# A change to a kernel

A Trainium2 kernel in raw Bass. Each change is traced through the code before it is run; then its result is given, and at the end why.

## The inputs

From the reference program:

~~~python
kernel_name = 'mk_rec_standalone_d1_rec_r8_7a23cd'
~~~

The reference program's inputs, by name, type and shape:

~~~text
r_dense_inputs: float32 [2048, 13]
r_sparse_inputs: int32 [2048, 26]
L0_rec_emb_tables: float32 [26, 12500, 64]
L0_rec_bot_W0: float32 [13, 512]
L0_rec_bot_b0: float32 [512]
L0_rec_bot_g0: float32 [512]
L0_rec_bot_beta0: float32 [512]
L0_rec_bot_W1: float32 [512, 256]
L0_rec_bot_b1: float32 [256]
L0_rec_bot_g1: float32 [256]
L0_rec_bot_beta1: float32 [256]
L0_rec_bot_W2: float32 [256, 64]
L0_rec_bot_b2: float32 [64]
L0_rec_bot_g2: float32 [64]
L0_rec_bot_beta2: float32 [64]
L0_rec_top_W0: float32 [415, 512]
L0_rec_top_b0: float32 [512]
L0_rec_top_g0: float32 [512]
L0_rec_top_beta0: float32 [512]
L0_rec_top_W1: float32 [512, 256]
L0_rec_top_b1: float32 [256]
L0_rec_top_g1: float32 [256]
L0_rec_top_beta1: float32 [256]
L0_rec_top_W2: float32 [256, 1]
L0_rec_top_b2: float32 [1]
L0_rec_top_g2: float32 [1]
L0_rec_top_beta2: float32 [1]
~~~

## The kernel

This version passes the check below. Lines that stand in the diff are not repeated here, as marked.

~~~python
from contextlib import ExitStack
import concourse.bass as bass
from concourse import mybir
F32 = mybir.dt.float32
I32 = mybir.dt.int32
U32 = mybir.dt.uint32
ALU = mybir.AluOpType
ACT = mybir.ActivationFunctionType
P = 128
B = 2048
NF = 26
V = NF + 1
D = 64
VOCAB = 12500
DENSE = 13
H0, H1 = 512, 256
K0, K1 = H0 // P, H1 // P
EPS = 1e-5
QUAD = 32
NQ = P // QUAD
# ... lines 21 to 27 stand in the diff
RX = UNIT // NQ
ZM = NF
CHUNK = 512
CHUNKS = B // CHUNK
CU = CHUNK // UNIT
PW = NF
PARAMS = {}
for _net in ("bot", "top"):
    for _layer, _w in ((0, K0), (1, K1), (2, 1)):
        for _what in ("b", "g", "beta"):
            PARAMS[_net, _what, _layer] = (sum(w for _, w in PARAMS.values()), _w)
PARAMS["top", "W", 2] = (sum(w for _, w in PARAMS.values()), K1)
NPARAM = sum(w for _, w in PARAMS.values())
def group_pairs(g):
    return range(g * GROUP, min((g + 1) * GROUP, TP))
def quadrant_columns(q):
    return min(ZC, NF - ZC * q)
def rec_program(nc, idx, table, dense_t, params, identity, bw0, bw1, bw2, tw0x, twx, tw1, out):
    ctx = ExitStack()
    with ctx:
        def sb(name, shape, dt=F32):
            return ctx.enter_context(nc.sbuf_tensor(name, shape, dt))
        def ps(name, shape):
            return ctx.enter_context(nc.psum_tensor(name, shape, F32))
        def sem(name):
            return ctx.enter_context(nc.semaphore(name))
        idx_raw = sb("idx_raw", [P, PARTS * PW], I32)
        idx_neg = sb("idx_neg", [P, PARTS * PW])
        idx_wrapped = sb("idx_wrapped", [P, PARTS * PW])
        idx_clamped = sb("idx_clamped", [P, (PARTS + SLOTS) * PW])
# ... lines 58 to 65 stand in the diff
        hidden1 = sb("hidden1", [P, K1, B])
        dense_sb = sb("dense_sb", [DENSE, B])
        par = sb("par", [P, NPARAM])
        ident = sb("ident", [P, P])
        bw0_sb = sb("bw0_sb", [DENSE, H0])
        w1_sb = {"bot": sb("bw1_sb", [P, K0, H1]), "top": sb("tw1_sb", [P, K0, H1])}
        w1_scaled = sb("w1_scaled", [P, K0, H1])
        bw2_sb = sb("bw2_sb", [P, K1, 2 * D])
        w2_scaled = sb("w2_scaled", [P, K1, 2 * D])
        tw0_sb = sb("tw0_sb", [P, ZC, H0])
        twx_sb = sb("twx_sb", [P, H0])
        stats = {("bot", 0): sb("stats_b0", [P, K0, CHUNKS, 6]), ("bot", 1): sb("stats_b1", [P, K1, CHUNKS, 6]),
                 ("bot", 2): sb("stats_b2", [P, 1, CHUNKS, 6]), ("top", 0): sb("stats_t0", [P, K0, PARTS, 6]),
                 ("top", 1): sb("stats_t1", [P, K1, CHUNKS, 6])}
        norm = {key: sb("norm_%s%d" % key, [P, 10, K0]) for key in
                [(n, l) for n in ("bot", "top") for l in range(3)]}
        moments = {key: sb("moments_%s%d" % key, [P, K0, 2]) for key in stats}
        bias1 = {"bot": sb("bias1_bot", [P, K1]), "top": sb("bias1_top", [P, K1])}
        bias2 = {"bot": sb("bias2_bot", [P, 1]), "top": sb("bias2_top", [P, 1])}
# ... lines 85 to 90 stand in the diff
        neg_mean = sb("neg_mean", [P, 1])
        logit_sq = sb("logit_sq", [P, CHUNK])
# ... lines 93 to 102 stand in the diff
        bw1_loaded = sem("bw1_loaded")
        ident_loaded = sem("ident_loaded")
        top_loaded = sem("top_loaded")
        base_ready = sem("base_ready")
        idx_step = sem("idx_step")
        cleared = sem("cleared")
        consts_ready = sem("consts_ready")
# ... lines 110 to 115 stand in the diff
        z_started = sem("z_started")
        z_done = sem("z_done")
        z_taken_v = sem("z_taken_v")
        z_taken_a = sem("z_taken_a")
# ... lines 120 to 130 stand in the diff
        scaled_a = {k: sem("scaled_a_%s%d" % k) for k in (("bot", 0), ("top", 0))}
        fold_done = {k: sem("fold_done_%s%d" % k) for k in scaled_v}
        bias_ready = {k: sem("bias_ready_%s%d" % k) for k in scaled_v}
        x_ready = sem("x_ready")
        logits_done = sem("logits_done")
        logit_summed = sem("logit_summed")
        mean_ready = sem("mean_ready")
        sq_summed = sem("sq_summed")
        mean_done = sem("mean_done")
        sqmean_done = sem("sqmean_done")
        prob_ready = sem("prob_ready")
        stored = sem("stored")
        def p_col(net, what, layer):
            at, width = PARAMS[net, what, layer]
# ... lines 145 to 159 stand in the diff
        @block.sync
        def _(sp):
            sp.dma_start(idx_raw[:, :], idx).then_inc(idx_loaded, 16)
            sp.dma_start(dense_sb[:, :], dense_t).then_inc(bottom_loaded, 16)
            sp.dma_start(bw0_sb[:, :], bw0).then_inc(bottom_loaded, 16)
            sp.dma_start(par[:, :], params).then_inc(bottom_loaded, 16)
            sp.dma_start(w1_sb["bot"][:, :, :], bw1.rearrange("(k p) n -> p k n", p=P)).then_inc(bw1_loaded, 16)
            for dup in range(2):
                sp.dma_start(bw2_sb[:, :, dup * D:(dup + 1) * D],
                             bw2.rearrange("(k p) n -> p k n", p=P)).then_inc(bw1_loaded, 16)
            sp.dma_start(ident[:, :], identity).then_inc(ident_loaded, 16)
            sp.dma_start(tw0_sb[:, :, :], tw0x).then_inc(top_loaded, 16)
            sp.dma_start(twx_sb[:, :], twx).then_inc(top_loaded, 16)
            sp.dma_start(w1_sb["top"][:, :, :], tw1.rearrange("(k p) n -> p k n", p=P)).then_inc(top_loaded, 16)
            sp.wait_ge(prob_ready, 1)
            sp.dma_start(out, prob[0:P:QUAD, :, :].rearrange("p a b -> p (a b)")).then_inc(stored, 16)
            sp.wait_ge(stored, 16)
        @block.gpsimd
        def _(pool):
# ... lines 179 to 185 stand in the diff
                    for k in range(TP):
                        for h in range(2):
                            col = 2 * k + h
                            pool.indirect_dma_start(
# ... lines 190 to 195 stand in the diff
                if k >= len(out_bank):
                    pe.wait_ge(relu_done[net, layer], k - len(out_bank) + 1)
                return out_bank[k % len(out_bank)]
            def fold_shift(net, weights, layer, width):
                pe.wait_ge(coef_ready[net, layer], 1)
                shift = norm[net, layer][:, 9, :]
                kn = layer_width(net, layer)
                for o in range(width):
                    for k in range(kn):
                        mm = nc.tensor.matmul(small[:, o:o + 1], weights[:, k, o * P:(o + 1) * P],
                                              shift[:, k:k + 1], start=(k == 0), stop=(k == kn - 1))
                mm.then_inc(fold_done[net, layer], 1)
            def layer1(net):
                fold_shift(net, w1_sb[net], 0, K1)
                pe.wait_ge(scaled_v[net, 0], 1)
                pe.wait_ge(scaled_a[net, 0], 1)
                for ch in range(CHUNKS):
                    for o in range(K1):
                        bank = layer_out(net, 1, ch * K1 + o)
                        for k in range(K0):
                            mm = nc.tensor.matmul(bank, w1_scaled[:, k, o * P:(o + 1) * P],
                                                  hidden0[:, k, ch * CHUNK:(ch + 1) * CHUNK],
                                                  start=(k == 0), stop=(k == K0 - 1))
                        mm.then_inc(mm_done[net, 1], 1)
            pe.wait_ge(bottom_loaded, 48)
            for ch in range(CHUNKS):
                for o in range(K0):
                    bank = layer_out("bot", 0, ch * K0 + o)
                    nc.tensor.matmul(bank, bw0_sb[:, o * P:(o + 1) * P], dense_sb[:, ch * CHUNK:(ch + 1) * CHUNK],
                                     start=True, stop=True).then_inc(mm_done["bot", 0], 1)
            pe.wait_ge(bw1_loaded, 48)
            pe.wait_ge(relu_done["bot", 0], CHUNKS * K0)
            layer1("bot")
            pe.wait_ge(bias_ready["bot", 0], 1)
            fold_shift("bot", bw2_sb, 1, 1)
            pe.wait_ge(scaled_v["bot", 1], 1)
            pe.wait_ge(relu_done["bot", 1], CHUNKS * K1)
            for ch in range(CHUNKS):
                bank = layer_out("bot", 2, ch)
                for k in range(K1):
                    mm = nc.tensor.matmul(bank, w2_scaled[:, k, :], hidden1[:, k, ch * CHUNK:(ch + 1) * CHUNK],
                                          start=(k == 0), stop=(k == K1 - 1))
                mm.then_inc(mm_done["bot", 2], 1)
            pe.wait_ge(bias_ready["bot", 1], 1)
# ... lines 240 to 246 stand in the diff
                        pairs = group_pairs(g)
                        pe.wait_ge(landed[s][g], (it + 1) * (len(pairs) * 2 * 16))
                        if g >= 2:
                            pe.wait_ge(tt_written, i * GROUPS + (g - 1))
                        for c, k in enumerate(pairs):
                            tr = nc.tensor.transpose(tr_bank[g % 2][:, c * P:(c + 1) * P],
                                                     emb[:, s, k, :, :].rearrange("p h d -> p (h d)"),
                                                     ident[:, :])
                        tr.then_inc(transposed, 1)
                    pe.wait_ge(tt_written, (i + 1) * GROUPS)
# ... lines 257 to 273 stand in the diff
                        for c in range(ZC):
# ... lines 275 to 282 stand in the diff
            for k in range(K1):
                mm = nc.tensor.matmul(small[:, 8:9], ones[:, :], shift_w2[:, k:k + 1],
                                      start=(k == 0), stop=(k == K1 - 1))
            mm.then_inc(fold_done["top", 1], 1)
            pe.wait_ge(scaled_v["top", 1], 2)
            pe.wait_ge(relu_done["top", 1], CHUNKS * K1)
            for k in range(K1):
                for j in range(CHUNKS):
                    mm = nc.tensor.matmul(out_bank[0][QUAD * j:QUAD * (j + 1), :], tw2_rep[:, k, :],
                                          hidden1[:, k, j * CHUNK:(j + 1) * CHUNK],
                                          start=(k == 0), stop=(k == K1 - 1))
            mm.then_inc(logits_done, 1)
            pe.wait_ge(logit_summed, 1)
            nc.tensor.matmul(out_bank[1][:, 0:1], mean_of[:, :], logit_sum[:, :],
                             start=True, stop=True).then_inc(mean_done, 1)
            pe.wait_ge(sq_summed, 1)
            nc.tensor.matmul(out_bank[2][:, 0:1], mean_of[:, :], sq_sum[:, :],
                             start=True, stop=True).then_inc(sqmean_done, 1)
        @block.scalar
        def _(act):
            def relu_blocks(net, layer, blocks, dest, bias):
                for n, (o, ch) in enumerate(blocks):
# ... lines 305 to 317 stand in the diff
                                                scale=norm[net, 0][:, 8, k:k + 1])
                last.then_inc(scaled_a[net, 0], 1)
                act.wait_ge(bias_ready[net, 0], 1)
                relu_blocks(net, 1, [(o, ch) for ch in range(CHUNKS) for o in range(K1)], hidden1, bias1[net])
            act.wait_ge(bottom_loaded, 48)
            relu_blocks("bot", 0, [(o, ch) for ch in range(CHUNKS) for o in range(K0)], hidden0,
# ... lines 324 to 359 stand in the diff
                                 accum_out=logit_sum[:, :]).then_inc(logit_summed, 1)
            act.wait_ge(logit_summed, 1)
# ... lines 362 to 368 stand in the diff
                                 scale=norm["top", 2][:, 8, 0:1],
                                 bias=norm["top", 2][:, 9, 0:1]).then_inc(prob_ready, 1)
        @block.vector
        def _(dve):
            def chain(semaphore, count):
                done = [count]
                def step(ins):
                    done[0] += 1
                    ins.then_inc(semaphore, 1)
                    dve.wait_ge(semaphore, done[0])
                return step
            def block_stats(net, layer, blocks, src):
                for n, (o, ch) in enumerate(blocks):
                    dve.wait_ge(relu_done[net, layer], n + 1)
                    last = nc.vector.bn_stats(stats[net, layer][:, o, ch, :],
                                              src[:, o, ch * CHUNK:(ch + 1) * CHUNK])
                last.then_inc(stats_done[net, layer], 1)
                dve.wait_ge(stats_done[net, layer], 1)
            def scale_of(net, layer, step):
                v = norm[net, layer]
                w = layer_width(net, layer)
                dve.wait_ge(std_ready[net, layer], 1)
                step(nc.vector.reciprocal(v[:, 2, 0:w], v[:, 1, 0:w]))
                nc.vector.tensor_tensor(v[:, 3, 0:w], v[:, 2, 0:w], p_col(net, "g", layer), ALU.mult)
                step(nc.vector.tensor_tensor(v[:, 4, 0:w], v[:, 2, 0:w], v[:, 2, 0:w], ALU.mult))
                step(nc.vector.scalar_tensor_tensor(out=v[:, 5, 0:w], in0=v[:, 4, 0:w], scalar=-0.5,
                                                    in1=v[:, 0, 0:w], op0=ALU.mult, op1=ALU.mult))
                step(nc.vector.scalar_tensor_tensor(out=v[:, 8, 0:w], in0=v[:, 5, 0:w], scalar=1.5,
                                                    in1=v[:, 3, 0:w], op0=ALU.add, op1=ALU.mult))
            def coefficients(net, layer):
                v = norm[net, layer]
                w = layer_width(net, layer)
                step = chain(bn_step[net, layer], 0)
                for k in range(w):
                    last = nc.vector.bn_aggr(moments[net, layer][:, k, :],
# ... lines 404 to 410 stand in the diff
                                        ALU.subtract).then_inc(coef_ready[net, layer], 1)
            def layer1(net):
                coefficients(net, 0)
                for k in range(K0 // 2):
                    last = nc.vector.tensor_scalar_mul(w1_scaled[:, k, :], w1_sb[net][:, k, :],
                                                       norm[net, 0][:, 8, k:k + 1])
                last.then_inc(scaled_v[net, 0], 1)
                dve.wait_ge(fold_done[net, 0], 1)
                nc.vector.tensor_tensor(bias1[net][:, :], small[:, 0:K1], p_col(net, "b", 1),
                                        ALU.add).then_inc(bias_ready[net, 0], 1)
                block_stats(net, 1, [(o, ch) for ch in range(CHUNKS) for o in range(K1)], hidden1)
            def make_rows(step, cols):
                step(nc.vector.tensor_scalar(idx_neg[:, cols], idx_raw[:, cols], 0.0, float(VOCAB),
                                             ALU.is_lt, ALU.mult))
                step(nc.vector.tensor_tensor(idx_wrapped[:, cols], idx_raw[:, cols], idx_neg[:, cols], ALU.add))
                step(nc.vector.tensor_scalar(idx_clamped[:, cols], idx_wrapped[:, cols], 0.0, float(VOCAB - 1),
                                             ALU.max, ALU.min))
            def stage_part(s, cols):
                nc.vector.tensor_tensor(stage[:, s, :], idx_clamped[:, cols], table_base[:, :],
                                        ALU.add).then_inc(slot_open, 1)
            dve.wait_ge(idx_loaded, 16)
            step = chain(idx_step, 0)
            make_rows(step, slice(0, SLOTS * PW))
            dve.wait_ge(base_ready, 2)
            for s in range(SLOTS):
                stage_part(s, slice(s * PW, (s + 1) * PW))
            make_rows(step, slice(SLOTS * PW, PARTS * PW))
# ... lines 438 to 445 stand in the diff
            layer1("bot")
            coefficients("bot", 1)
            for k in range(K1):
                last = nc.vector.tensor_scalar_mul(w2_scaled[:, k, :], bw2_sb[:, k, :], norm["bot", 1][:, 8, k:k + 1])
            last.then_inc(scaled_v["bot", 1], 1)
            dve.wait_ge(fold_done["bot", 1], 1)
            nc.vector.tensor_tensor(bias2["bot"][:, :], small[:, 0:1], p_col("bot", "b", 2),
                                    ALU.add).then_inc(bias_ready["bot", 1], 1)
# ... lines 454 to 478 stand in the diff
            dve.wait_ge(coef_ready["top", 1], 1)
            nc.vector.tensor_tensor(shift_w2[:, :], norm["top", 1][:, 9, 0:K1], p_col("top", "W", 2),
                                    ALU.mult).then_inc(scaled_v["top", 1], 1)
            for k in range(K1):
                last = nc.vector.tensor_scalar(tw2_rep[:, k, :], ones[:, 0:QUAD], p_col("top", "W", 2)[:, k:k + 1],
                                               norm["top", 1][:, 8, k:k + 1], ALU.mult, ALU.mult)
            last.then_inc(scaled_v["top", 1], 1)
            dve.wait_ge(fold_done["top", 1], 1)
            nc.vector.tensor_tensor(bias2["top"][:, :], small[:, 8:9], p_col("top", "b", 2),
                                    ALU.add).then_inc(bias_ready["top", 1], 1)
            dve.wait_ge(mean_done, 1)
# ... lines 490 to 497 stand in the diff
    import numpy as np
    import concourse.bacc as bacc
    from concourse import mybir as mb
    from concourse.bass_utils import run_bass_kernel_spmd as run
    def get(name):
        return np.ascontiguousarray(inputs[name])
    def columns(vec):
        return vec.reshape(-1, P).T
    dense_t = get("r_dense_inputs").reshape(CHUNKS, UNIT, CU, DENSE).transpose(3, 0, 2, 1).reshape(DENSE, B)
    idx = get("r_sparse_inputs").reshape(CHUNKS, UNIT, CU // 2, 2, TP, 2)
    idx = idx.transpose(5, 1, 0, 2, 4, 3).reshape(P, PARTS * PW)
    params = np.zeros((P, NPARAM), np.float32)
    for (net, what, layer), (at, width) in PARAMS.items():
        vec = get("L0_rec_%s_%s%d" % (net, what, layer)).reshape(-1)
        if vec.size < P:
            vec = np.tile(vec, P // vec.size)
        params[:, at:at + width] = columns(vec)
    w0 = get("L0_rec_top_W0")
    twx = np.zeros((P, H0), np.float32)
    twx[0:D] = w0[0:D]
    tw0x = np.zeros((P, ZC, H0), np.float32)
    for row, (n, m) in enumerate(zip(*np.triu_indices(V, k=1))):
        q, c = divmod(m - 1, ZC)
        tw0x[QUAD * q + n, c] = w0[D + row]
    arrays = {
        "idx": np.ascontiguousarray(idx),
        "table": get("L0_rec_emb_tables").reshape(NF * VOCAB, D),
        "dense_t": np.ascontiguousarray(dense_t),
        "params": params,
        "identity": np.eye(P, dtype=np.float32),
        "bw0": get("L0_rec_bot_W0"), "bw1": get("L0_rec_bot_W1"), "bw2": get("L0_rec_bot_W2"),
        "tw0x": tw0x, "twx": twx, "tw1": get("L0_rec_top_W1"),
    }
    nc = bacc.Bacc("TRN2", target_bir_lowering=False, num_devices=1)
    args = [nc.dram_tensor(k, a.shape, mb.dt.from_np(a.dtype), kind="ExternalInput").ap() for k, a in arrays.items()]
    out = nc.dram_tensor("out", (CHUNKS, CHUNK), mb.dt.float32, kind="ExternalOutput").ap()
    rec_program(nc, *args, out)
    result = run(nc, [arrays], core_ids=[0])
    return result.results[0]["out"].reshape(B, 1)
~~~

## The check

Each version is built for the chip and then run in the instruction-level simulator with its race detector on. The run must end, and the outputs must be finite and agree with the reference within bounds. A version can fail by a data race, a semaphore race, a deadlock, NaN or inf, wrong values, a read of memory that it has not written, or a refusal by the build. The simulator fills memory that was never written with NaN and refuses most reads of bytes that still belong to an earlier tile. The race detector takes semaphore waits and drains, with what follows from them, as order. Queue order serves between TensorE's matmuls and transposes, except in the row-tile case below; on another engine it does not order a compute instruction's write after an earlier compute instruction's read, whatever the distance. It also counts as data races, when nothing orders them, two engines on one PSUM bank and 32-partition quadrant, reads included; two matmuls from different row tiles of one tiling mode into one bank and quadrant; and two Pool instructions in which different Q7 cores both read or both write the same 16 partitions, the cores being counted from each operand's start partition. A wait on an engine's compute instruction covers its earlier compute instructions. Most reads of SBUF or PSUM bytes last written under another tensor's name are refused, padding included.

## Change 1, to the kernel above

~~~diff
--- before.py
+++ after.py
@@ -21,7 +21,12 @@
 ZC = 7
 UNIT = P // 2
 PARTS = B // (2 * UNIT)
-SLOTS = 4
+SLOTS = 3
+LOOPS = (PARTS - 1) // SLOTS
+LAST = PARTS - 1
+LAST_SLOT = LAST % SLOTS
+LAST_GROUPS = ((0, 8), (8, 12), (12, 13))
+HALF = H0 // 2
 TP = NF // 2
 GROUP = 4
 GROUPS = -(-TP // GROUP)
@@ -58,8 +63,11 @@
         table_base = sb("table_base", [P, PW], I32)
         stage = sb("stage", [P, SLOTS, PW], U32)
         emb = sb("emb", [P, SLOTS, TP, 2, D])
-        TT = sb("TT", [P, 2, UNIT, V])
+        emb_last = emb[:, LAST_SLOT, :, :, :].rearrange("p k h d -> p (k h d)").rearrange(
+            "p (h k d) -> p h k d", h=2, k=TP)
+        TT = sb("TT", [P, SLOTS, UNIT, V])
         Zs = sb("Zs", [P, ZC, 2 * UNIT])
+        pre0 = sb("pre0", [P, 2, HALF])
         x_all = sb("x_all", [P, B])
         x_raw = sb("x_raw", [P, B])
         hidden0 = sb("hidden0", [P, K0, B])
@@ -85,6 +93,7 @@
         shift_w2 = sb("shift_w2", [P, K1])
         tw2_rep = sb("tw2_rep", [P, K1, QUAD])
         ones = sb("ones", [P, P])
+        eps_col = sb("eps_col", [P, 1])
         mean_of = sb("mean_of", [P, P])
         logits = sb("logits", [P, CHUNK])
         logit_sum = sb("logit_sum", [P, 1])
@@ -93,10 +102,9 @@
         sq_sum = sb("sq_sum", [P, 1])
         prob = sb("prob", [P, UNIT, CU])
         tr_bank = [ps("tr_bank%d" % k, [P, GROUP * P]) for k in range(2)]
-        z_bank = [ps("z_bank%d" % k, [P, 512]) for k in range(4)]
-        l0_bank = [ps("l0_bank%d" % k, [P, 512]) for k in range(2)]
-        acc_bank = tr_bank + l0_bank
-        out_bank = [bank[:, :] for bank in z_bank]
+        z_bank = [ps("z_bank%d" % k, [P, 512]) for k in range(2)]
+        l0_bank = [ps("l0_bank%d" % k, [P, 512]) for k in range(K0)]
+        out_bank = [bank[:, :] for bank in l0_bank]
         small = tr_bank[1]
         idx_loaded = sem("idx_loaded")
         bottom_loaded = sem("bottom_loaded")
@@ -110,6 +118,7 @@
         slot_open = sem("slot_open")
         part_started = sem("part_started")
         landed = [[sem("landed%d_%d" % (s, g)) for g in range(GROUPS)] for s in range(SLOTS)]
+        landed_last = [[sem("landed_last%d_%d" % (h, g)) for g in range(len(LAST_GROUPS))] for h in range(2)]
         transposed = sem("transposed")
         tt_written = sem("tt_written")
         tt_x_written = sem("tt_x_written")
@@ -120,11 +129,22 @@
         l0_done = sem("l0_done")
         l0_relu = sem("l0_relu")
         top0_stats = sem("top0_stats")
+        last_transposed = sem("last_transposed")
+        last_tt_v = sem("last_tt_v")
+        last_tt_a = sem("last_tt_a")
+        last_z_done = sem("last_z_done")
+        last_taken_v = sem("last_taken_v")
+        last_taken_a = sem("last_taken_a")
+        last_l0 = sem("last_l0")
+        pre0_a = sem("pre0_a")
+        pre0_v = sem("pre0_v")
+        last_back = sem("last_back")
+        last_relu_a = sem("last_relu_a")
+        last_relu_v = sem("last_relu_v")
         mm_done = {k: sem("mm_done_%s%d" % k) for k in (("bot", 0), ("bot", 1), ("bot", 2), ("top", 1))}
         relu_done = {k: sem("relu_done_%s%d" % k) for k in mm_done}
         stats_done = {k: sem("stats_done_%s%d" % k) for k in mm_done}
         bn_step = {k: sem("bn_step_%s%d" % k) for k in norm}
-        var_ready = {k: sem("var_ready_%s%d" % k) for k in norm}
         std_ready = {k: sem("std_ready_%s%d" % k) for k in norm}
         coef_ready = {k: sem("coef_ready_%s%d" % k) for k in norm}
         scaled_v = {k: sem("scaled_v_%s%d" % k) for k in (("bot", 0), ("bot", 1), ("top", 0), ("top", 1))}
@@ -145,15 +165,30 @@
             return par[:, at:at + width]
         def layer_width(net, layer):
             return PARAMS[net, "b", layer][1]
-        def take_z(copy, bank, h, quadrants):
+        def take_z(copy, bank, h, quadrants, x0=0, x1=RX):
             for j in quadrants:
-                src = bank[QUAD * j:QUAD * j + V, 0:RX * ZM].rearrange("p (x c) -> p x c", c=ZM)
+                src = bank[QUAD * j:QUAD * j + V, x0 * ZM:x1 * ZM].rearrange("p (x c) -> p x c", c=ZM)
                 for q in range(NQ):
                     w = quadrant_columns(q)
                     dst = Zs[QUAD * q:QUAD * q + V, 0:w, :].rearrange(
-                        "p c (h x j) -> p h x j c", h=2, j=NQ)[:, h, :, j, :]
+                        "p c (h x j) -> p h x j c", h=2, j=NQ)[:, h, x0:x1, j, :]
                     last = copy(dst, src[:, :, ZC * q:ZC * q + w])
             return last
+        def last_blocks(g):
+            k0, k1 = LAST_GROUPS[g]
+            return [(k, min(k + 2, k1)) for k in range(k0, k1, 2)]
+        def last_tt(copy, h, g, f):
+            nb, n0 = len(last_blocks(g)), 2 * LAST_GROUPS[g][0]
+            bank = tr_bank[(h * len(LAST_GROUPS) + g) % 2]
+            src = bank[f * D:(f + 1) * D, 0:nb * P].rearrange("p (j e b) -> p j e b", j=nb, e=2)
+            if g == len(LAST_GROUPS) - 1:
+                return copy(TT[0:D, h, :, n0:n0 + 2].rearrange("p b e -> p e b"), src[:, 0, :, :])
+            dst = TT[0:D, h, :, n0:n0 + 4 * nb].rearrange("p b (j n) -> p j n b", n=4)
+            return copy(dst[:, :, 2 * f:2 * f + 2, :], src)
+        def upper_copies(n):
+            return n - n // len(LAST_GROUPS)
+        def last_columns(h):
+            return slice(LAST * 2 * UNIT + h * UNIT, LAST * 2 * UNIT + (h + 1) * UNIT)
         def act_copy(dst, src):
             return nc.scalar.activation(dst, src, ACT.Copy)
         block = ctx.enter_context(nc.Block())
@@ -179,7 +214,7 @@
             for e in range(2):
                 pool.iota(table_base[e * UNIT:(e + 1) * UNIT, :], pattern=[[2 * VOCAB, TP], [0, 2]],
                           base=e * VOCAB, channel_multiplier=0).then_inc(base_ready, 1)
-            with pool.Fori(0, PARTS // SLOTS) as it:
+            with pool.Fori(0, LOOPS) as it:
                 for s in range(SLOTS):
                     pool.wait_ge(slot_open, it * SLOTS + (s + 1))
                     pool.sem_inc(part_started, 1)
@@ -190,6 +225,16 @@
                                 out=emb[:, s, k, h, :], out_offset=None, in_=table,
                                 in_offset=bass.IndirectOffsetOnAxis(ap=stage[:, s, col:col + 1], axis=0),
                             ).then_inc(landed[s][k // GROUP], 16)
+            pool.wait_ge(slot_open, PARTS)
+            pool.sem_inc(part_started, 1)
+            for h in range(2):
+                for g, (k0, k1) in enumerate(LAST_GROUPS):
+                    for k in range(k0, k1):
+                        col = 2 * k + h
+                        pool.indirect_dma_start(
+                            out=emb_last[:, h, k, :], out_offset=None, in_=table,
+                            in_offset=bass.IndirectOffsetOnAxis(ap=stage[:, LAST_SLOT, col:col + 1], axis=0),
+                        ).then_inc(landed_last[h][g], 16)
         @block.tensor
         def _(pe):
             def layer_out(net, layer, k):
@@ -240,7 +285,7 @@
             pe.wait_ge(ident_loaded, 16)
             pe.wait_ge(top_loaded, 48)
             pe.wait_ge(cleared, 1)
-            with pe.Fori(0, PARTS // SLOTS) as it:
+            with pe.Fori(0, LOOPS) as it:
                 for s in range(SLOTS):
                     i = it * SLOTS + s
                     for g in range(GROUPS):
@@ -257,17 +302,17 @@
                     pe.wait_ge(tt_x_written, i + 1)
                     pe.sem_inc(z_started, 1)
                     for h in range(2):
-                        bank = z_bank[s % 2 * 2 + h]
+                        bank = z_bank[h]
                         for x in range(RX):
                             for j in range(NQ):
-                                one = TT[h * D:(h + 1) * D, s % 2, x * NQ + j, :]
+                                one = TT[h * D:(h + 1) * D, s, x * NQ + j, :]
                                 mm = nc.tensor.matmul(bank[QUAD * j:QUAD * j + V, x * ZM:(x + 1) * ZM],
                                                       one, one[:, 1:V], start=True, stop=True)
                         mm.then_inc(z_done, 1)
                     pe.wait_ge(z_taken_v, (i + 1) * 2)
                     pe.wait_ge(z_taken_a, (i + 1) * 2)
                     for o in range(K0):
-                        acc = acc_bank[o][:, 0:2 * UNIT]
+                        acc = l0_bank[o][:, 0:2 * UNIT]
                         cols = slice(o * P, (o + 1) * P)
                         nc.tensor.matmul(acc, twx_sb[:, cols], x_all[:, bass.ds(i * (2 * UNIT), 2 * UNIT)],
                                          start=True, stop=False)
@@ -275,8 +320,49 @@
                             mm = nc.tensor.matmul(acc, tw0_sb[:, c, cols], Zs[:, c, :],
                                                   start=False, stop=(c == ZC - 1))
                         mm.then_inc(l0_done, 1)
-                    pe.wait_ge(l0_relu, i * K0 + 2)
-            pe.wait_ge(l0_relu, PARTS * K0)
+            pe.wait_ge(l0_relu, LAST * K0)
+            for h in range(2):
+                for g in range(len(LAST_GROUPS)):
+                    n = h * len(LAST_GROUPS) + g
+                    pe.wait_ge(landed_last[h][g], (LAST_GROUPS[g][1] - LAST_GROUPS[g][0]) * 16)
+                    if n >= 2:
+                        pe.wait_ge(last_tt_v, n - 1)
+                        pe.wait_ge(last_tt_a, upper_copies(n - 1))
+                    for c, (k, k_end) in enumerate(last_blocks(g)):
+                        tr = nc.tensor.transpose(tr_bank[n % 2][0:(k_end - k) * D, c * P:(c + 1) * P],
+                                                 emb_last[:, h, k:k_end, :].rearrange("p k d -> p (k d)"),
+                                                 ident[:, :])
+                    tr.then_inc(last_transposed, 1)
+                pe.wait_ge(last_tt_v, (h + 1) * len(LAST_GROUPS))
+                pe.wait_ge(last_tt_a, upper_copies((h + 1) * len(LAST_GROUPS)))
+                pe.wait_ge(tt_x_written, PARTS)
+                for y in range(2):
+                    for x in range(y * RX // 2, (y + 1) * RX // 2):
+                        for j in range(NQ):
+                            one = TT[0:D, h, x * NQ + j, :]
+                            mm = nc.tensor.matmul(z_bank[y][QUAD * j:QUAD * j + V, x * ZM:(x + 1) * ZM],
+                                                  one, one[:, 1:V], start=True, stop=True)
+                    mm.then_inc(last_z_done, 1)
+                pe.wait_ge(last_taken_v, (h + 1) * 2)
+                pe.wait_ge(last_taken_a, (h + 1) * 2)
+                for t in range(2):
+                    for c in range(-1, ZC):
+                        for f in range(2):
+                            acc = l0_bank[t][f * UNIT:(f + 1) * UNIT, 0:P]
+                            cols = slice(f * HALF + t * P, f * HALF + (t + 1) * P)
+                            if c < 0:
+                                mm = nc.tensor.matmul(acc, x_all[:, last_columns(h)], twx_sb[:, cols],
+                                                      start=True, stop=False)
+                            else:
+                                mm = nc.tensor.matmul(acc, Zs[:, c, h * UNIT:(h + 1) * UNIT],
+                                                      tw0_sb[:, c, cols], start=False, stop=(c == ZC - 1))
+                    mm.then_inc(last_l0, 1)
+                for t, (copied, relu) in enumerate(((pre0_a, last_relu_a), (pre0_v, last_relu_v))):
+                    pe.wait_ge(copied, h + 1)
+                    if h > 0:
+                        pe.wait_ge(relu, h)
+                    nc.tensor.transpose(l0_bank[2 + t][:, 0:P], pre0[:, h, t * P:(t + 1) * P],
+                                        ident[:, :]).then_inc(last_back, 1)
             layer1("top")
             pe.wait_ge(scaled_v["top", 1], 1)
             pe.wait_ge(bias_ready["top", 0], 1)
@@ -305,13 +391,14 @@
                     act.wait_ge(mm_done[net, layer], n + 1)
                     nc.scalar.activation(dest[:, o, ch * CHUNK:(ch + 1) * CHUNK], out_bank[n % len(out_bank)],
                                          ACT.Relu, bias=bias[:, o:o + 1]).then_inc(relu_done[net, layer], 1)
-            def std(net, layer):
-                act.wait_ge(var_ready[net, layer], 1)
-                w = layer_width(net, layer)
-                nc.scalar.activation(norm[net, layer][:, 1, 0:w], norm[net, layer][:, 0, 0:w],
-                                     ACT.Sqrt).then_inc(std_ready[net, layer], 1)
+            def std(net, layer, var, ready, count):
+                act.wait_ge(ready, count)
+                nc.scalar.activation(norm[net, layer][:, 1, 0:layer_width(net, layer)], var, ACT.Sqrt,
+                                     bias=eps_col[:, :]).then_inc(std_ready[net, layer], 1)
+            def layer_std(net, layer):
+                std(net, layer, moments[net, layer][:, 0:layer_width(net, layer), 1], bn_step[net, layer], 1)
             def layer1(net):
-                std(net, 0)
+                layer_std(net, 0)
                 act.wait_ge(coef_ready[net, 0], 1)
                 for k in range(K0 // 2, K0):
                     last = nc.scalar.activation(w1_scaled[:, k, :], w1_sb[net][:, k, :], ACT.Copy,
@@ -324,36 +411,55 @@
                         p_col("bot", "b", 0))
             act.wait_ge(bw1_loaded, 48)
             layer1("bot")
-            std("bot", 1)
+            layer_std("bot", 1)
             act.wait_ge(bias_ready["bot", 1], 1)
             relu_blocks("bot", 2, [(0, ch) for ch in range(CHUNKS)], x_raw[:, :].rearrange("p (a b) -> p a b", a=1),
                         bias2["bot"])
-            std("bot", 2)
+            layer_std("bot", 2)
             act.wait_ge(coef_ready["bot", 2], 1)
             nc.scalar.activation(x_all[:, :], x_raw[:, :], ACT.Identity, scale=norm["bot", 2][:, 8, 0:1],
                                  bias=norm["bot", 2][:, 9, 0:1]).then_inc(x_ready, 1)
             act.wait_ge(x_ready, 1)
             act.wait_ge(cleared, 1)
-            with act.Fori(0, PARTS // SLOTS) as it:
+            with act.Fori(0, LOOPS) as it:
                 for s in range(SLOTS):
                     i = it * SLOTS + s
                     for h in range(2):
                         half = slice(h * D, (h + 1) * D)
-                        last = nc.scalar.activation(TT[half, s % 2, :, NF:V].rearrange("p b v -> p (b v)"),
+                        last = nc.scalar.activation(TT[half, s, :, NF:V].rearrange("p b v -> p (b v)"),
                                                     x_all[half, bass.ds(i * (2 * UNIT) + h * UNIT, UNIT)],
                                                     ACT.Copy)
                     last.then_inc(tt_x_written, 1)
                     for h in range(2):
                         act.wait_ge(z_done, i * 2 + (h + 1))
-                        take_z(act_copy, z_bank[s % 2 * 2 + h], h, (2, 3)).then_inc(z_taken_a, 1)
+                        take_z(act_copy, z_bank[h], h, (2, 3)).then_inc(z_taken_a, 1)
                     for o in range(K0):
                         act.wait_ge(l0_done, i * K0 + (o + 1))
                         nc.scalar.activation(hidden0[:, o, bass.ds(i * (2 * UNIT), 2 * UNIT)],
-                                             acc_bank[o][:, 0:2 * UNIT], ACT.Relu,
+                                             l0_bank[o][:, 0:2 * UNIT], ACT.Relu,
                                              bias=p_col("top", "b", 0)[:, o:o + 1]).then_inc(l0_relu, 1)
+            for h in range(2):
+                last = nc.scalar.activation(TT[0:D, h, :, NF:V].rearrange("p b v -> p (b v)"),
+                                            x_all[0:D, last_columns(h)], ACT.Copy)
+            last.then_inc(tt_x_written, 1)
+            for h in range(2):
+                for g in range(len(LAST_GROUPS) - 1):
+                    act.wait_ge(last_transposed, h * len(LAST_GROUPS) + g + 1)
+                    last_tt(act_copy, h, g, 1).then_inc(last_tt_a, 1)
+                for y in range(2):
+                    act.wait_ge(last_z_done, h * 2 + y + 1)
+                    take_z(act_copy, z_bank[y], h, (2, 3), y * RX // 2, (y + 1) * RX // 2).then_inc(last_taken_a, 1)
+                act.wait_ge(last_l0, h * 2 + 1)
+                nc.scalar.activation(pre0[:, h, 0:P], l0_bank[0][:, 0:P], ACT.Copy).then_inc(pre0_a, 1)
+                act.wait_ge(last_back, h * 2 + 1)
+                for f in range(2):
+                    last = nc.scalar.activation(hidden0[:, 2 * f, last_columns(h)],
+                                                l0_bank[2][:, f * UNIT:(f + 1) * UNIT], ACT.Relu,
+                                                bias=p_col("top", "b", 0)[:, 2 * f:2 * f + 1])
+                last.then_inc(last_relu_a, 1)
             act.wait_ge(top_loaded, 48)
             layer1("top")
-            std("top", 1)
+            layer_std("top", 1)
             act.wait_ge(logits_done, 1)
             act.wait_ge(bias_ready["top", 1], 1)
             nc.scalar.activation(logits[:, :], out_bank[0], ACT.Relu, bias=bias2["top"][:, :],
@@ -362,7 +468,7 @@
             act.wait_ge(mean_ready, 1)
             nc.scalar.activation(logit_sq[:, :], logits[:, :], ACT.Square, bias=neg_mean[:, :],
                                  accum_out=sq_sum[:, :]).then_inc(sq_summed, 1)
-            std("top", 2)
+            std("top", 2, out_bank[2][:, 0:1], sqmean_done, 1)
             act.wait_ge(coef_ready["top", 2], 1)
             nc.scalar.activation(prob[:, :, :].rearrange("p b u -> p u b"),
                                  logits[:, :].rearrange("p (u b) -> p u b", u=CU), ACT.Sigmoid,
@@ -404,7 +510,7 @@
                                              stats[net, layer][:, k, :, :].rearrange("p a b -> p (a b)"))
                 step(last)
                 mean, var = moments[net, layer][:, 0:w, 0], moments[net, layer][:, 0:w, 1]
-                nc.vector.tensor_scalar_add(v[:, 0, 0:w], var, EPS).then_inc(var_ready[net, layer], 1)
+                step(nc.vector.tensor_scalar_add(v[:, 0, 0:w], var, EPS))
                 scale_of(net, layer, step)
                 step(nc.vector.tensor_tensor(v[:, 7, 0:w], v[:, 8, 0:w], mean, ALU.mult))
                 nc.vector.tensor_tensor(v[:, 9, 0:w], p_col(net, "beta", layer), v[:, 7, 0:w],
@@ -438,8 +544,9 @@
             nc.vector.memset(Zs[:, :, :], 0.0).then_inc(cleared, 1)
             nc.vector.memset(idx_clamped[:, PARTS * PW:(PARTS + SLOTS) * PW], 0.0).then_inc(consts_ready, 1)
             nc.vector.memset(ones[:, :], 1.0).then_inc(consts_ready, 1)
+            nc.vector.memset(eps_col[:, :], EPS).then_inc(consts_ready, 1)
             nc.vector.memset(mean_of[:, :], 1.0 / (QUAD * B)).then_inc(consts_ready, 1)
-            dve.wait_ge(consts_ready, 3)
+            dve.wait_ge(consts_ready, 4)
             dve.wait_ge(bottom_loaded, 48)
             block_stats("bot", 0, [(o, ch) for ch in range(CHUNKS) for o in range(K0)], hidden0)
             dve.wait_ge(bw1_loaded, 48)
@@ -454,25 +561,47 @@
             block_stats("bot", 2, [(0, ch) for ch in range(CHUNKS)], x_raw[:, :].rearrange("p (a b) -> p a b", a=1))
             coefficients("bot", 2)
             dve.wait_ge(cleared, 1)
-            with dve.Fori(0, PARTS // SLOTS) as it:
+            with dve.Fori(0, LOOPS) as it:
                 for s in range(SLOTS):
                     i = it * SLOTS + s
                     for g in range(GROUPS):
                         n0, w = 2 * group_pairs(g)[0], 2 * len(group_pairs(g))
                         dve.wait_ge(transposed, i * GROUPS + (g + 1))
                         nc.vector.tensor_copy(
-                            TT[:, s % 2, :, n0:n0 + w].rearrange("p b n -> p n b"),
+                            TT[:, s, :, n0:n0 + w].rearrange("p b n -> p n b"),
                             tr_bank[g % 2][:, 0:w * UNIT].rearrange("p (n b) -> p n b", n=w),
                         ).then_inc(tt_written, 1)
                     stage_part(s, bass.ds((i + SLOTS) * PW, PW))
                     for h in range(2):
                         dve.wait_ge(z_done, i * 2 + (h + 1))
-                        take_z(nc.vector.tensor_copy, z_bank[s % 2 * 2 + h], h, (0, 1)).then_inc(z_taken_v, 1)
+                        take_z(nc.vector.tensor_copy, z_bank[h], h, (0, 1)).then_inc(z_taken_v, 1)
                     for o in range(K0):
                         dve.wait_ge(l0_relu, i * K0 + (o + 1))
                         nc.vector.bn_stats(stats["top", 0][:, o, bass.ds(i, 1), :].rearrange("p a b -> p (a b)"),
                                            hidden0[:, o, bass.ds(i * (2 * UNIT), 2 * UNIT)],
                                            ).then_inc(top0_stats, 1)
+            for h in range(2):
+                for g in range(len(LAST_GROUPS)):
+                    dve.wait_ge(last_transposed, h * len(LAST_GROUPS) + g + 1)
+                    last_tt(nc.vector.tensor_copy, h, g, 0).then_inc(last_tt_v, 1)
+                for y in range(2):
+                    dve.wait_ge(last_z_done, h * 2 + y + 1)
+                    take_z(nc.vector.tensor_copy, z_bank[y], h, (0, 1), y * RX // 2,
+                           (y + 1) * RX // 2).then_inc(last_taken_v, 1)
+                dve.wait_ge(last_l0, h * 2 + 2)
+                nc.vector.tensor_copy(pre0[:, h, P:HALF], l0_bank[1][:, 0:P]).then_inc(pre0_v, 1)
+                dve.wait_ge(last_back, h * 2 + 2)
+                for f in range(2):
+                    o = 2 * f + 1
+                    last = nc.vector.tensor_scalar(hidden0[:, o, last_columns(h)],
+                                                   l0_bank[3][:, f * UNIT:(f + 1) * UNIT],
+                                                   p_col("top", "b", 0)[:, o:o + 1], 0.0, ALU.add, ALU.max)
+                last.then_inc(last_relu_v, 1)
+            dve.wait_ge(last_relu_a, 2)
+            dve.wait_ge(last_relu_v, 2)
+            for o in range(K0):
+                nc.vector.bn_stats(stats["top", 0][:, o, LAST, :],
+                                   hidden0[:, o, LAST * 2 * UNIT:B]).then_inc(top0_stats, 1)
             dve.wait_ge(top0_stats, PARTS * K0)
             layer1("top")
             coefficients("top", 1)
@@ -490,8 +619,9 @@
             nc.vector.tensor_scalar_mul(neg_mean[:, :], out_bank[1][:, 0:1], -1.0).then_inc(mean_ready, 1)
             dve.wait_ge(sqmean_done, 1)
             v = norm["top", 2]
-            nc.vector.tensor_scalar_add(v[:, 0, 0:1], out_bank[2][:, 0:1], EPS).then_inc(var_ready["top", 2], 1)
-            scale_of("top", 2, chain(bn_step["top", 2], 0))
+            step = chain(bn_step["top", 2], 0)
+            step(nc.vector.tensor_scalar_add(v[:, 0, 0:1], out_bank[2][:, 0:1], EPS))
+            scale_of("top", 2, step)
             nc.vector.tensor_scalar(v[:, 9, 0:1], neg_mean[:, :], v[:, 8, 0:1], p_col("top", "beta", 2),
                                     ALU.mult, ALU.add).then_inc(coef_ready["top", 2], 1)
 def kernel(**inputs):
~~~

### Trace

1. Hunks in order.
- Constants: SLOTS 4→3, LOOPS=15//3=5, LAST=15, LAST_SLOT=0, LAST_GROUPS, HALF=256.
- SBUF: `emb_last` (a view of emb slot 0), TT with SLOTS slots, `pre0`, `eps_col`.
- PSUM: 2 tr, 2 z and 4 l0 banks; `out_bank` becomes the l0 banks.
- Semaphores: landed_last (6), twelve last-part ones; var_ready dropped.
- `take_z` gains x0, x1; helpers `last_blocks`, `last_tt`, `upper_copies`, `last_columns`.
- Pool: 5 trips, then 26 gathers into `emb_last`.
- PE: TT[s], z_bank[h], l0_bank[o]; the `l0_relu` wait at the trip's end goes; a last part follows.
- ACT: `std` takes its source and semaphore as arguments, with bias eps_col; last part.
- DVE: `step` in place of `var_ready`; eps memset; last part; tail add through `step`.

2. Space. PSUM holds 2+2+4=8 tensors of 512 fp32, which is exactly 8 banks. In SBUF, emb loses 6656 bytes, TT gains 6912 and pre0 adds 2048: growth is about 2 KiB. Small.

3. Pool slots. Does the last gather overwrite emb slot 0 while part 12 is still read? `pool.wait_ge(slot_open, PARTS)` needs 16. DVE gives 3 at the start and one per part, so the 16th comes from part 12 (s=0), after `dve.wait_ge(transposed, ...)` for all four groups. Those transposes have read emb slot 0, and the staged columns are part 15's. Parts 13 and 14 stage indices 16 and 17; the last column is 18*26=468, and idx_clamped has 19*26=494. The landed counts for the last part are 8, 4 and 1 gathers times 16, matching `(k1-k0)*16`. Closed.

4. Main-loop PSUM with the `l0_relu` wait gone. May PE write l0_bank[o] for part i+1 while ACT reads part i? PE first waits `z_taken_a >= (i+2)*2`. ACT gives those after its four relus of part i, and a wait on an instruction covers its earlier ones. z_bank[h] is rewritten only after both z_taken waits of the previous part; tr banks only after `tt_written (i+1)*GROUPS`. ACT takes quadrants 2 and 3, DVE takes 0 and 1, so one z bank is never shared by quadrant. Row tiles h=0 and h=1 write different banks.

5. TT and Zs. DVE writes TT[s] for part i after the z_done waits of part i-1, which cover the readers of part i-3. ACT likewise. Zs of part i+1 is written by ACT after l0_done of part i and by DVE after l0_relu. Both hold.

6. Last-part transposes, n=0..5. n=2 waits v≥1, a≥upper_copies(1)=1; n=4 waits v≥3, a≥upper_copies(3)=2; n=5 waits v≥4, a≥3; the ends wait 3/2 and 6/4. ACT makes two copies per h, so 4 in all. Each covers the previous user of bank n%2. DVE reads partitions 0-63 and ACT 64-127 of the tr bank, so quadrants differ. Features land at n0+4j+2f+e: group 0 fills 0..15, group 1 16..23, group 2 24..25, and x fills 26. `tt_x_written` reaches 15+1=16=PARTS. Values and counts agree.

7. Last Z and layer 0. For h, y writes z_bank[y] columns x*26 with x in 0..7 or 8..15; `take_z` reads x0*ZM:x1*ZM of the same bank. At h=1 the banks are rewritten after last_taken_v and last_taken_a reach 2. The layer-0 product puts batch on partitions: acc is l0_bank[t][f*64:(f+1)*64, 0:128]. The two interleaved groups f=0 and f=1 sit in quadrants 0-1 and 2-3. Does one `start=True` clear the other's bits? The Trainium skill's PSUM page limits the cleared zero region to the bank and the quadrants written, so the groups are independent.

8. Transposing back. pre0[:, h, t*128:...] transposed into l0_bank[2+t] gives columns (f, b), and block o=2f+t since HALF is two blocks. ACT takes o=0,2 and DVE o=1,3. PE waits `copied >= h+1`, so h=1 cannot overwrite l0_bank[t] early, and `relu >= h` guards banks 2 and 3. The first write to l0 banks follows `l0_relu 60`. bn_stats of index 15 waits for last_relu_a 2 and last_relu_v 2; top0_stats reaches 60+4=64. Closed by those waits.

9. New `std`. For most layers ACT waits `bn_step >= 1`, the increment on the last bn_aggr, and reads moments in SBUF. DVE then writes v[:,0] and only reads moments, and `scale_of` waits std_ready before using v[:,1]. eps_col is written by a DVE memset before `dve.wait_ge(consts_ready, 4)`, and bn_step comes after it on DVE, so ACT's bias read is ordered. No fault for these five.

10. The sixth, ("top", 2), has another source. ACT: `std("top", 2, out_bank[2][:, 0:1], sqmean_done, 1)`. It waits sqmean_done≥1 and reads l0_bank[2], partitions 0-127, column 0. DVE: `dve.wait_ge(sqmean_done, 1)`, then `step(nc.vector.tensor_scalar_add(v[:, 0, 0:1], out_bank[2][:, 0:1], EPS))`, reading the same column of the same bank in all four quadrants. Does anything order the two? The removed `var_ready` did: ACT read the SBUF result after DVE's add. Now DVE's add signals only bn_step["top",2], which ACT does not wait on here. ACT signals std_ready, which DVE waits on inside `scale_of`, after the add. Earlier edges (logit_summed, mean_ready, sq_summed) all precede both reads. So both engines are released by the same PE increment with no edge between their reads.

11. Does it matter that both only read? The check counts two engines on one bank and quadrant, reads included, and the skill's PSUM page says that a ScalarE read with a VectorE read of one bank × quadrant raises PSUM_COLLISION. It is a bank conflict.

12. Anything met earlier? Small (tr_bank[1]) in the top fold is written after last_tt waits of 6 and 4; top layer 1's first writes to out_bank follow coef_ready top 0, which comes after last_relu_a and last_relu_v. No cyclic wait appeared: PE, ACT and DVE each wait only on earlier stages of the last part. Unseen lines do not touch out_bank[2] at the tail as far as the printed code shows.

13. Weighing. Values, counts and slots of the last part hold. The one fault is the unordered double read of out_bank[2] after sqmean_done, present on every schedule because no edge exists. The forecast is a PSUM bank conflict between ACT's Sqrt and DVE's add, reported as a data race.

Verdict before the run: it fails with a data race (chance of passing: 4 in 100).

### Result

The version failed with a data race.

~~~text
PsumBankConflict: PSUM bank conflict (core 0): Activation READ(l0_bank2) and the earlier DVE READ(l0_bank2) both use PSUM bank 6, partitions 0-31, and nothing orders them: the earlier instruction is DVE instruction #541 and engine Activation is only synchronized with DVE instructions through #540.
Prior Instruction I-2450 : DVE TensorScalarPtr wait:S[sqmean_done]>=1 out=[dt.float32@norm_top2_set:[[40, 128], [1, 1]]] in=[dt.float32@l0_bank2_set:[[512, 128], [1, 1]], 0.00001] op0=AluOpType.add reverse0=False op1=AluOpType.bypass reverse1=False apply_transpose=False is_tensor_scalar_addr=False is_scalar_tensor_tensor=False is_tensor_tensor_scan=False negate_second_output=False  update:S[bn_step_top2]++1
Current Instruction I-1830 : ACT Activation wait:S[sqmean_done]>=1 out=[dt.float32@norm_top2_set+4:[[40, 128], [1, 1]]] in=[dt.float32@l0_bank2_set:[[512, 128], [1, 1]], dt.float32@eps_col_set:[[1, 128], [1, 1]], 1, 0] func=ActivationFunctionType.Sqrt  update:S[std_ready_top2]++1
~~~

## Trying a fix

Step 10 found it: ACT's Sqrt (I-1830) and DVE's add (#541, I-2450) both read l0_bank2, PSUM bank 6, after sqmean_done alone. One read must wait for the other. Holding DVE for std_ready keeps Sqrt's direct start; no other printed pair shows the slip.

~~~diff
--- before.py
+++ after.py
@@ -618,5 +618,5 @@
             dve.wait_ge(mean_done, 1)
             nc.vector.tensor_scalar_mul(neg_mean[:, :], out_bank[1][:, 0:1], -1.0).then_inc(mean_ready, 1)
-            dve.wait_ge(sqmean_done, 1)
+            dve.wait_ge(std_ready["top", 2], 1)
             v = norm["top", 2]
             step = chain(bn_step["top", 2], 0)
~~~

DVE now reads out_bank[2] only after the Sqrt that raises std_ready, and ACT's own wait on sqmean_done carries the matmul's order to DVE. The Sqrt waits for nothing that DVE does after this point, so no cycle arises; the repeated wait in scale_of passes at once. No count or space changes. The remaining risk is a second fault behind the first, probably small since this read stands near the end. Chance of passing: 92 in 100.

The patched version passed the check.

The run confirms the order: DVE's add now reads `out_bank[2]` after the Sqrt. The patched version was not run on a chip. The patch cures the fault and gives up only the overlap of the two reads, which is what the check refuses; the Sqrt's direct start from PSUM stays. "One read must wait for the other" is too strong: taking one read off that bank would also serve.

## Why change 1 failed

The deciding rule is the check's: two engines on one PSUM bank and quadrant, reads included, need an order. In the earlier passing kernel the same DVE read stood, but ACT took its input from SBUF after `var_ready`, which the add raised.

A chip is exposed too (not run): the Trainium skill's PSUM page measured a ScalarE read against a VectorE read on one bank × quadrant raising `PSUM_COLLISION`, with wrong data, when the accesses overlap. Release by one increment makes overlap possible.

The trace in hindsight. The forecast was right. Step 10 decided it by pairing the two reads released by `sqmean_done` and finding that the removed `var_ready` had been the only order between the add and the Sqrt; step 11 supplied the rule that reads count.

Recounted: `slot_open` is i+4 after part i, so 16 comes at part 12; `upper_copies` gives 1, 2, 3 and 4 for n = 1, 3, 4 and 6; `top0_stats` is 60+4=64; SBUF growth is about 2 KiB.

Step 12 calls lines at the tail unseen, but each line marked there stands in the diff; after `logits_done` only the `sqmean_done` matmul, the Sqrt and the add use `out_bank[2]`. The patched version settles that the last part's slots, counts and quadrant-split groups meet this check, since those lines are the same in it.

To carry over. When a change drops a semaphore and lets an engine read a PSUM result directly instead of another engine's SBUF copy, check whether that other engine still uses the same bank and quadrant with nothing ordering the two; two reads on different engines need an order as well.
